# A change to a kernel

A Trainium2 kernel in raw Bass. Each change is traced through the code before it is run; then its result is given, and at the end why.

## The inputs

From the reference program:

~~~python
kernel_name = 'mk_prb_d1_jaxref_r8_040e68'
_drawn_inputs = setup_inputs
def setup_inputs(seed: int=0):
    np.random.seed(seed)
    _w = jnp.asarray
    def _L0_attn_setup():
        import jax, jax.numpy as jnp
        import numpy as np
        from jax import lax
        B, L, H = (2, 128, 256)
        E, N, TR, K = (512, 16, 128, 4)
        key = jax.random.key(seed)
        ks = jax.random.split(key, 10)
        s = lambda d: 1.0 / np.sqrt(d)
        return {'input_states': jax.random.normal(ks[0], (B, L, H), jnp.float32), 'W_in': jax.random.normal(ks[1], (H, 2 * E), jnp.float32) * s(H), 'conv_kernel': jax.random.normal(ks[2], (E, 1, K), jnp.float32) * s(K), 'conv_bias': jax.random.normal(ks[3], (E,), jnp.float32) * 0.01, 'W_x': jax.random.normal(ks[4], (E, TR + 2 * N), jnp.float32) * s(E), 'W_dt': jax.random.normal(ks[5], (TR, E), jnp.float32) * s(TR), 'b_dt': jax.random.normal(ks[6], (E,), jnp.float32) * 0.01, 'W_out': jax.random.normal(ks[7], (E, H), jnp.float32) * s(E), 'A_log': jax.random.uniform(ks[8], (E, N), jnp.float32, 0.0, 2.0), 'D': jax.random.normal(ks[9], (E,), jnp.float32)}
    _L0_attn_in = _L0_attn_setup()
    def _L0_ffn_setup():
        import jax, jax.numpy as jnp
        import numpy as np
        B, S, H, E, K, I = (2, 128, 256, 32, 8, 96)
        key = jax.random.key(seed)
        ks = jax.random.split(key, 5)
        scaled = lambda k, shp, fan: jax.random.normal(k, shp, jnp.float32) * fan ** (-0.5)
        return {'hidden_states': jax.random.normal(ks[0], (B, S, H), jnp.float32), 'router_w': scaled(ks[1], (E, H), H), 'w_gate': scaled(ks[2], (E, H, I), H), 'w_up': scaled(ks[3], (E, H, I), H), 'w_down': scaled(ks[4], (E, I, H), I)}
    _L0_ffn_in = _L0_ffn_setup()
    _d = {'L0_attn_input_states': _L0_attn_in['input_states'], 'L0_attn_W_in': _L0_attn_in['W_in'], 'L0_attn_conv_kernel': _L0_attn_in['conv_kernel'], 'L0_attn_conv_bias': _L0_attn_in['conv_bias'], 'L0_attn_W_x': _L0_attn_in['W_x'], 'L0_attn_W_dt': _L0_attn_in['W_dt'], 'L0_attn_b_dt': _L0_attn_in['b_dt'], 'L0_attn_W_out': _L0_attn_in['W_out'], 'L0_attn_A_log': _L0_attn_in['A_log'], 'L0_attn_D': _L0_attn_in['D'], 'L0_ffn_router_w': _L0_ffn_in['router_w'], 'L0_ffn_w_gate': _L0_ffn_in['w_gate'], 'L0_ffn_w_up': _L0_ffn_in['w_up'], 'L0_ffn_w_down': _L0_ffn_in['w_down']}
    _x0 = _d['L0_attn_input_states']
    _d['L0_attn_input_states'] = jax.random.normal(jax.random.fold_in(jax.random.key(seed), 1), (16, 256, 256), dtype=_x0.dtype)
    del _x0
    return _d
def setup_inputs(seed=0):
    import zlib
    import numpy as np
    out = dict(_drawn_inputs(seed))
    spreads = {}
    factors = {'L0_attn_conv_bias': 8.0, 'L0_attn_b_dt': 22.201}
    for name, (base, spread) in spreads.items():
        noise = np.random.default_rng([zlib.crc32(name.encode()), seed]).standard_normal(out[name].shape)
        drawn = base * np.exp(spread * noise) if base else spread * noise
        out[name] = jnp.asarray(drawn.astype(out[name].dtype))
    for name, factor in factors.items():
        out[name] = (out[name] * factor).astype(out[name].dtype)
    return out
~~~

## The kernel

This version passes the check below. Parts that the changes do not touch are left out, as marked.

~~~python
from contextlib import ExitStack
import concourse.bass as bass
from concourse import mybir
F32 = mybir.dt.float32
F32R = mybir.dt.float32r
ALU = mybir.AluOpType
ACT = mybir.ActivationFunctionType
AX_X = mybir.AxisListType.X
P = 128
def build(nc, x_d, w_in_d, conv_k_d, conv_b_d, w_x_d, w_dt_d, b_dt_d, w_out_d, a_log_d, d_d,
          router_d, w_gate_d, w_up_d, w_down_d, out_d):
    BLOCKS, T, H = x_d.shape
    E, NS = a_log_d.shape
    TAPS = conv_k_d.shape[2]
    R = w_dt_d.shape[0]
    X, _, U = w_gate_d.shape
    TT, HT, ET = T // P, H // P, E // P
    UT = X * U // P
    PAIRS = UT // 2
    TOPK = 8
    assert (TT, HT, ET, R, NS) == (2, 2, 4, P, 16) and BLOCKS % 2 == 0 and UT == 24
    HALVES = [2, 2, 1, 0, 2, 2, 2, 2, 2, 1, 1, 1, 2, 1, 1, 2]
    AHEAD, EARLY = 4, 2
    assert HALVES[0] == 2 and len(HALVES) == NS and sum(HALVES) == 2 * PAIRS
    def halves(s):
        return range(sum(HALVES[:s]), sum(HALVES[:s + 1]))
    PAIR_AT = [s for p in range(PAIRS) for s in range(NS) if 2 * p + 1 in halves(s)]
    def pairs_at(s, first):
        return [p for p in [PAIR_AT.index(s) + (EARLY if first else 0)] if p < PAIRS] if s in PAIR_AT else []
    FRONT = ["xnT", "hid0", "hid1", "logits", "weightsT", "low", "dt0", "dt1", "C"]
    STEP = {"xnT": 1, "hid0": 2, "hid1": 3, "logits": 4, "weightsT": 8, "low": 9, "dt0": 10, "dt1": 11, "C": 12}
    TAP_STEP = (5, 6)
    GATE_STEP = (13, 14)
    BY_SCALAR = [name for name in FRONT if name not in ("xnT", "logits")]
    NF, NA = len(FRONT), len(BY_SCALAR)
    BCH = 2
    CHUNKS = NS // BCH
    RING = 3
    WGROUPS = 4
    def pieces(p):
        found = []
        for t in range(2):
            at = (2 * p + t) * P
            for e in range(at // U, (at + P - 1) // U + 1):
                found.append((t, max(e * U - at, 0), min((e + 1) * U - at, P), e))
        return found
    assert all(len(pieces(p)) == 4 for p in range(PAIRS)) and PAIRS % RING == 0
    with ExitStack() as ctx:
        def sb(name, shape, dtype=F32):
            return ctx.enter_context(nc.sbuf_tensor(name, shape, dtype))
        def pb(name, shape):
            return ctx.enter_context(nc.psum_tensor(name, shape, F32))
        def sem(name):
            return ctx.enter_context(nc.semaphore(name))
        w_gate = [sb(f"w_gate_{x}", [P, HT, UT * P], F32R) for x in ("hi", "lo")]
        w_up = [sb(f"w_up_{x}", [P, HT, UT * P], F32R) for x in ("hi", "lo")]
        w_in = [sb(f"w_in_{x}", [P, HT, 2 * E], F32R) for x in ("hi", "lo")]
        router = [sb(f"router_{x}", [P, HT, X], F32R) for x in ("hi", "lo")]
        w_x = sb("w_x", [P, ET, R + 2 * NS])
        w_dt = sb("w_dt", [P, E])
        w_out = sb("w_out", [P, ET, H])
        ident = sb("ident", [P, P])
        neg_a = sb("neg_a", [P, ET, NS])
        conv_k = sb("conv_k", [P, ET, TAPS])
        conv_b = sb("conv_b", [P, ET])
        b_dt = sb("b_dt", [P, ET])
        d_quarter = sb("d_quarter", [P, ET])
        x_in = sb("x_in", [P, TT, H])
        stats = sb("stats", [P, TT, 6])
        moments = sb("moments", [P, TT, 2])
        var_eps = sb("var_eps", [P, TT])
        minus_half = sb("minus_half", [P, TT])
        eps = sb("eps", [P, TT])
# ... lines 74 to 87 left out
        PAD = TAPS - 1
# ... lines 89 to 96 left out
        b_rep = sb("b_rep", [P, 2, BCH, T])
        rw_rep = sb("rw_rep", [P, RING, 2, T])
        w_down = sb("w_down", [P, RING, 2, H])
        decay = sb("decay", [P, 2, ET, T])
        state = sb("state", [P, 2, ET, T])
        acc = sb("acc", [P, TT, E])
        moe = sb("moe", [P, RING, 2, T])
        res = sb("res", [P, TT, H])
        staging = [x.rearrange("p a b -> p (a b)") for x in (dt[:, 1, :, :], du2[:, 1, :, :], gate2[:, :, :], w_out[:, :, :])]
# ... lines 106 to 110 left out
        rw_dram = nc.dram_tensor("rw_dram", [2, X, T], F32).ap()
        b_dram = nc.dram_tensor("b_dram", [2, NS, T], F32).ap()
# ... lines 113 to 145 left out
        gate_read = sem("gate_read")
        conv_step = sem("conv_step")
        conv_tanh = sem("conv_tanh")
        u2_ready = sem("u2_ready")
        z_ready = sem("z_ready")
        soft_step = sem("soft_step")
        dt_ready = sem("dt_ready")
        du_ready = sem("du_ready")
        b_loaded = [sem(f"b_loaded{c}") for c in range(2)]
        rw_loaded = [sem(f"rw_loaded{m}") for m in range(RING)]
        w_down_loaded = [sem(f"w_down_loaded{m}") for m in range(RING)]
        decay_ready = sem("decay_ready")
        b_ready = sem("b_ready")
        scanned = sem("scanned")
        turned = sem("turned")
        added = sem("added")
        pair_filled = sem("pair_filled")
        pair_tanh = sem("pair_tanh")
        pair_mul = sem("pair_mul")
        pair_ready = sem("pair_ready")
        pair_used = sem("pair_used")
        y_turned = sem("y_turned")
        y_step = sem("y_step")
        y_ready = sem("y_ready")
        out_filled = sem("out_filled")
        res_loaded = sem("res_loaded")
        res_ready = sem("res_ready")
        stored = sem("stored")
        def wait_alone(eng, signal, value):
            if not isinstance(value, int):
                eng.wait_ge(started, 1)
            eng.wait_ge(signal, value)
        splits = [(w_in[0][:, k, :], w_in[1][:, k, :], w_in_d[k * P:(k + 1) * P, :]) for k in range(HT)]
        es, us = X // WGROUPS, X // WGROUPS * U
        for g in range(WGROUPS):
            for dst, src in ((w_gate, w_gate_d), (w_up, w_up_d)):
                for k in range(HT):
                    splits.append((dst[0][:, k, g * us:(g + 1) * us], dst[1][:, k, g * us:(g + 1) * us],
                                   src[g * es:(g + 1) * es, k * P:(k + 1) * P, :].rearrange("e p i -> p e i")))
        PER_STEP = [2, 0, 2, 0, 2, 0, 2, 2, 2, 2] + [0] * (NS - 10)
        IN_MAIN = [4]
        assert sum(PER_STEP) + sum(IN_MAIN) == len(splits)
        SPLIT_AT = [range(sum(PER_STEP[:s]), sum(PER_STEP[:s + 1])) for s in range(NS)]
        MAIN_SPLIT_AT = [range(sum(PER_STEP) + sum(IN_MAIN[:s]), sum(PER_STEP) + sum(IN_MAIN[:s + 1])) for s in range(NS)]
        EARLY_PAIR_STEP = (8, 10)
        def staged_part(k):
            return staging[k % len(staging)][:, 0:splits[k][0].shape[1]]
        def split_lo(eng, k):
            hi, lo, _ = splits[k]
            eng.wait_ge(split_hi, k + 1)
            eng.tensor_tensor(lo, staged_part(k), hi.bitcast(F32), ALU.subtract).then_inc(split[k % 2], 1)
        def wait_split(eng, count):
            for by in split:
                eng.wait_ge(by, count // 2)
        def first_pair(i, p=0):
            return isinstance(i, int) and i == 0 and p == 0
        def filled(i, name):
            return i * NF + FRONT.index(name) + 1
        def read_a(i, name):
            return i * NA + BY_SCALAR.index(name) + 1
        def blocks(eng, body):
            body(0, 0, True, False)
            with eng.Fori(0, (BLOCKS - 2) // 2) as g:
                body(2 * g + 1, 1, False, False)
                body(2 * g + 2, 0, False, False)
            body(BLOCKS - 1, 1, False, True)
        block = ctx.enter_context(nc.Block())
        @block.sync
        def _(sp):
            def tokens(dram, i):
                one = dram[i, :, :] if isinstance(i, int) else dram[bass.ds(i, 1), :, :].rearrange("o t h -> (o t) h")
                return one.rearrange("(c p) h -> p c h", p=P)
            def load_x(i):
                sp.dma_start(x_in[:, :, :], tokens(x_d, i)).then_inc(x_loaded, 16)
            def load_rw(q, p):
                for t, lo, hi, e in pieces(p):
                    sp.dma_start(rw_rep[lo:hi, p % RING, t, :], rw_dram[q, e:e + 1, :].broadcast_to([hi - lo, T])).then_inc(rw_loaded[p % RING], 16)
            def load_down(p, tiles=(0, 1)):
                for t in tiles:
                    rows = w_down_d.rearrange("e i h -> (e i) h")[(2 * p + t) * P:(2 * p + t + 1) * P, :]
                    sp.dma_start(w_down[:, p % RING, t, :], rows).then_inc(w_down_loaded[p % RING], 16)
            load_x(0)
            sp.dma_start(router_rows, router_d).then_inc(w_small_loaded, 16)
            sp.dma_start(neg_a[:, :, :], a_log_d.rearrange("(c p) n -> p c n", p=P)).then_inc(w_small_loaded, 16)
            sp.dma_start(conv_k[:, :, :], conv_k_d.rearrange("(c p) o k -> p c (o k)", p=P)).then_inc(w_small_loaded, 16)
            for dst, src in ((conv_b, conv_b_d), (b_dt, b_dt_d), (d_quarter, d_d)):
                sp.dma_start(dst[:, :], src.rearrange("(c p) -> p c", p=P), allow_slow_non_contiguous=True).then_inc(w_small_loaded, 16)
            for k, (hi, lo, src) in enumerate(splits):
                m = k % len(staging)
                if k >= len(staging):
                    sp.wait_ge(split[k % 2], (k - len(staging)) // 2 + 1)
                dst = staged_part(k)
                if len(src.shape) == 3:
                    dst = dst.rearrange("p (e i) -> p e i", e=es)
                sp.dma_start(dst, src).then_inc(staged[m], 16)
                if k == 13:
                    sp.wait_ge(front_filled, 1)
                    load_x(1)
                    sp.wait_ge(rw_stored, 16)
                    for p in range(2):
                        load_rw(0, p)
                    for p in range(RING):
                        load_down(p)
                if k == 1:
                    sp.dma_start(w_x[:, :, :], w_x_d.rearrange("(k p) e -> p k e", p=P)).then_inc(w_front_loaded, 16)
                    sp.dma_start(w_dt[:, :], w_dt_d).then_inc(w_front_loaded, 16)
            wait_split(sp, len(splits))
            sp.dma_start(w_out[:, :, :], w_out_d.rearrange("(k p) h -> p k h", p=P)).then_inc(w_late_loaded, 16)
            def store(i):
                wait_alone(sp, res_ready, i + 1)
                sp.dma_start(tokens(out_d, i), res[:, :, :]).then_inc(stored, 16)
            def residual(i, first):
                if not first:
                    wait_alone(sp, stored, i * 16)
                sp.dma_start(res[:, :, :], tokens(x_d, i)).then_inc(res_loaded, 16)
            def main(i, q, first, last, ahead):
                for p in range(PAIRS):
                    if p + 2 < PAIRS or not last:
                        if not (first and p == 0):
                            sp.wait_ge(pair_ready, i * PAIRS + p)
                        load_rw(q if p + 2 < PAIRS else 1 - q, (p + 2) % PAIRS)
                    if p == 1 and ahead:
                        sp.wait_ge(front_filled, filled(i + 1, "xnT"))
                        load_x(i + 2)
                    if p == 3 and not first:
                        store(i - 1)
                    if p == 5:
                        residual(i, first)
                    if (p + 2 < PAIRS or not last) and not (first and p == 0):
                        sp.wait_ge(pair_used, i * PAIRS + p)
                        load_down((p + 2) % PAIRS, (0,))
                        if p == 9 and not last:
                            sp.wait_ge(rw_stored, (i + 2) * 16)
                        load_down((p + 2) % PAIRS, (1,))
            main(0, 0, True, False, True)
            with sp.Fori(0, (BLOCKS - 2) // 2 - 1) as g:
                main(2 * g + 1, 1, False, False, True)
                main(2 * g + 2, 0, False, False, True)
            main(BLOCKS - 3, 1, False, False, True)
            main(BLOCKS - 2, 0, False, False, False)
            main(BLOCKS - 1, 1, False, True, False)
            store(BLOCKS - 1)
            sp.wait_ge(stored, BLOCKS * 16)
            sp.wait_ge(rw_stored, BLOCKS * 16)
            sp.wait_ge(b_stored, BLOCKS * 16)
        @block.gpsimd
        def _(pool):
            pool.memset(minus_half[:, :], -0.5).then_inc(started, 1)
            pool.memset(eps[:, :], 1e-5).then_inc(started, 1)
            pool.memset(ident[:, :], 0.0).then_inc(zeroed, 1)
            pool.memset(hp[:, :, :, 0:PAD], 0.0).then_inc(zeroed, 1)
            pool.wait_ge(zeroed, 1)
            pool.affine_select(out=ident[:, :], in_=ident[:, :], compare_op=ALU.not_equal, fill=1.0, base=0,
                               pattern=[[-1, P]], channel_multiplier=1).then_inc(ident_ready, 1)
            def norm(i):
                pool.wait_ge(started, 2)
                pool.wait_ge(moments_ready, i + 1)
                pool.tensor_tensor(var_eps[:, :], moments[:, :, 1], eps[:, :], ALU.add).then_inc(var_ready, 1)
                pool.wait_ge(var_ready, i + 1)
                pool.tensor_tensor(rstd[:, :], var_eps[:, :], minus_half[:, :], ALU.pow).then_inc(rstd_ready, 1)
            def step_input(i, q):
                pool.wait_ge(dt_ready, i + 1)
                pool.tensor_tensor(du2[:, q, :, :], u2[:, q, :, :], dt[:, q, :, :], ALU.mult).then_inc(du_ready, 1)
            def state_input(i, q, n, m):
                if n == 0:
                    pool.wait_ge(du_ready, i + 1)
                if n % BCH == 0:
                    c = n // BCH
                    pool.wait_ge(b_loaded[c % 2], (i * (CHUNKS // 2) + c // 2 + 1) * 16)
                if not (isinstance(i, int) and i == 0 and n < 2):
                    pool.wait_ge(turned, i * NS + n - 1)
                pool.tensor_tensor(state[:, m, :, :], du2[:, q, :, :],
                                   b_rep[:, n // BCH % 2, n % BCH, :][:, None, :].broadcast_to([P, ET, T]), ALU.mult).then_inc(b_ready, 1)
            def weigh(i, p):
                pool.wait_ge(rw_loaded[p % RING], (i * (PAIRS // RING) + p // RING + 1) * 4 * 16)
                pool.wait_ge(pair_mul, i * PAIRS + p + 1)
                pool.tensor_tensor(moe[:, p % RING, :, :], moe[:, p % RING, :, :], rw_rep[:, p % RING, :, :], ALU.mult).then_inc(pair_ready, 1)
            def tap_1(i, q):
                pool.wait_ge(z_ready, i + 1)
                pool.tensor_tensor(conv[:, q, :, :], conv[:, q, :, :], tmp[:, q, :, :], ALU.add).then_inc(conv_step, 1)
            def gated(i, q):
                pool.wait_ge(y_ready, 2 * i + 1)
                pool.tensor_tensor(u2[:, q, :, :], u2[:, q, :, :], gate2[:, :, :], ALU.mult).then_inc(y_ready, 1)
            norm(0)
            for k in range(1, sum(PER_STEP), 2):
                split_lo(pool, k)
                if k == 3:
                    tap_1(0, 0)
            for p in range(2):
                weigh(0, p)
            step_input(0, 0)
            pool.memset(decay[:, :, :, 0:1], 0.0).then_inc(zeroed, 1)
            state_input(0, 0, 0, 0)
            def main(i, q, first, last):
                for s in range(NS):
                    if s == 1:
                        if not first:
                            weigh(i, 0)
                            gated(i - 1, 1 - q)
                    if s < NS - 1:
                        state_input(i, q, s + 1, (s + 1) % 2)
                    elif not last:
                        state_input(i + 1, 1 - q, 0, 0)
                    if not last and s == 0:
                        norm(i + 1)
                    if first:
                        for k in MAIN_SPLIT_AT[s][1::2]:
                            split_lo(pool, k)
                    for p in pairs_at(s - 1, first):
                        if (s > 1 or first) and p < PAIRS - 1:
                            weigh(i, p)
                    if s == 0 and not first:
                        weigh(i - 1, PAIRS - 1)
                    if not last and s == 4:
                        tap_1(i + 1, 1 - q)
                    if not last and s == 14:
                        step_input(i + 1, 1 - q)
            blocks(pool, main)
            weigh(BLOCKS - 1, PAIRS - 1)
            gated(BLOCKS - 1, 1)
        @block.scalar
        def _(act):
            act.wait_ge(w_small_loaded, 6 * 16)
            act.activation(neg_a[:, :, :], neg_a[:, :, :], ACT.Exp).then_inc(a_exp, 1)
            act.wait_ge(router_turned, 1)
            act.activation(router[0][:, :, :], front_ps[:, 0, 0:HT * X].rearrange("p (k e) -> p k e", k=HT), ACT.Copy).then_inc(router_hi, 1)
            def load_b(q, c):
                src = b_dram[q, c * BCH:(c + 1) * BCH, :]
                act.dma_start(b_rep[:, c % 2, :, :], src[None, :, :].broadcast_to([P, BCH, T])).then_inc(b_loaded[c % 2], 16)
            def decays(i, q, n, m):
                if n == 0:
                    act.wait_ge(dt_ready, i + 1)
                if not (isinstance(i, int) and i == 0 and n < 2):
                    act.wait_ge(scanned, i * NS + n - 1)
                for e in range(ET):
                    last = act.activation(decay[:, m, e, 1:T], dt[:, q, e, 1:T], ACT.Exp, scale=neg_a[:, e, n:n + 1])
                last.then_inc(decay_ready, 1)
            def pair(i, p):
                act.wait_ge(pair_filled, i * PAIRS + p + 1)
                if not (isinstance(i, int) and i == 0 and p < RING):
                    act.wait_ge(pair_used, i * PAIRS + p - RING + 1)
                act.activation(moe[:, p % RING, :, :], pair_ps[:, p % 2, 0, :, :], ACT.Tanh, scale=0.5).then_inc(pair_tanh, 1)
            def front(name, i, q):
                act.wait_ge(front_filled, filled(i, name))
                if name == "xnT":
                    act.activation(xnT[0][:, q, :, :], front_ps[:, :, :], ACT.Copy).then_inc(xnT_hi, 1)
                elif name in ("hid0", "hid1"):
                    e = 2 * (name == "hid1")
                    if first_pair(i) and name == "hid0":
                        act.wait_ge(zeroed, 2)
                    act.activation(hp[:, q, e:e + 2, PAD:], front_ps[:, :, :], ACT.Copy).then_inc(front_read_a, 1)
                elif name == "weightsT":
                    act.activation(rwT, front_ps[0:X, 0, :], ACT.Copy).then_inc(front_read_a, 1)
                    act.wait_ge(front_read_a, read_a(i, name))
                    act.dma_start(rw_dram[q, :, :], rwT).then_inc(rw_stored, 16)
                elif name == "low":
                    act.wait_ge(rw_stored, (i + 1) * 16)
                    act.activation(low[:, :], front_ps[:, 0, :], ACT.Copy, scale=0.5)
                    if not first_pair(i):
                        act.wait_ge(b_stored, i * 16)
                    act.activation(bcT[:, :], front_ps[0:2 * NS, 1, :], ACT.Copy, scale=0.5).then_inc(front_read_a, 1)
                    act.wait_ge(front_read_a, read_a(i, name))
                    act.dma_start(b_dram[q, :, :], bcT[0:NS, :]).then_inc(b_stored, 16)
                elif name == "C":
                    act.activation(c_tok[:, q, :, :], front_ps[:, 0, 0:TT * 2 * NS].rearrange("p (t n) -> p t n", t=TT),
                                   ACT.Copy, scale=0.25).then_inc(front_read_a, 1)
                elif name in ("dt0", "dt1"):
                    e = 2 * (name == "dt1")
                    for j in range(2):
                        last = act.activation(conv[:, q, e + j, :], front_ps[:, j, :], ACT.Identity, bias=b_dt[:, e + j:e + j + 1])
                    last.then_inc(front_read_a, 1)
            def gate(i, half):
                act.wait_ge(gate_filled, 2 * i + half + 1)
                if half == 0 and not first_pair(i):
                    act.wait_ge(y_ready, 2 * i)
                act.activation(gate2[:, 2 * half:2 * half + 2, :], front_ps[:, :, :], ACT.Tanh, scale=0.5).then_inc(gate_tanh, 1)
            def router_exp(i):
                act.wait_ge(lmax_ready, i * 2 + 2)
                act.activation(expl[:, :, :], logit[:, :, :], ACT.Exp).then_inc(expl_ready, 1)
            def conv_first(i, q):
                act.wait_ge(front_read_a, read_a(i, "hid1"))
                for e in range(ET):
                    act.activation(tmp[:, q, e, :], hp[:, q, e, 1:1 + T], ACT.Copy, scale=conv_k[:, e, 1:2])
                for e in range(ET):
                    last = act.activation(conv[:, q, e, :], hp[:, q, e, 0:T], ACT.Identity, bias=conv_b[:, e:e + 1], scale=conv_k[:, e, 0:1])
                last.then_inc(z_ready, 1)
            def conv_silu(i, q):
                act.wait_ge(conv_step, i * 3 + 3)
                act.activation(tmp[:, q, :, :], conv[:, q, :, :], ACT.Tanh, scale=0.5).then_inc(conv_tanh, 1)
            def minus_abs_exp(i, q):
                act.wait_ge(front_read_a, read_a(i, "dt1"))
                act.activation(tmp[:, q, :, :], conv[:, q, :, :], ACT.Abs).then_inc(soft_step, 1)
                act.wait_ge(soft_step, 3 * i + 1)
                act.activation(tmp[:, q, :, :], tmp[:, q, :, :], ACT.Exp, scale=-1.0).then_inc(soft_step, 1)
            def softplus(i, q):
                act.wait_ge(soft_step, 3 * i + 2)
                act.activation(tmp[:, q, :, :], tmp[:, q, :, :], ACT.Ln, bias=1.0).then_inc(soft_step, 1)
            def split_part_hi(k):
                act.wait_ge(staged[k % len(staging)], (k // len(staging) + 1) * 16)
                act.activation(splits[k][0], staged_part(k), ACT.Copy).then_inc(split_hi, 1)
            def first_state(i, q):
                if not (isinstance(i, int) and i == 0):
                    act.wait_ge(y_turned, i)
                for c in range(TT):
                    act.wait_ge(turned, i * NS + 1)
                    last = act.activation(acc[:, c, :], turn_ps[:, c, :], ACT.Copy, scale=c_tok[:, q, c, NS:NS + 1])
                last.then_inc(added, 1)
# ... lines 453 to 466 left out
            for s in range(NS):
                front_at(s, 0, 0)
                for k in SPLIT_AT[s]:
                    split_part_hi(k)
                if s in EARLY_PAIR_STEP:
                    pair(0, EARLY_PAIR_STEP.index(s))
            act.wait_ge(b_stored, 16)
            for c in range(2):
# ... lines 475 to 477 left out
            def main(i, q, first, last):
                for s in range(NS):
                    if s < NS - 1:
                        decays(i, q, s + 1, (s + 1) % 2)
                    elif not last:
                        decays(i + 1, 1 - q, 0, 0)
                    for p in pairs_at(s, first):
                        pair(i, p)
                    if s == 1:
                        first_state(i, q)
                    if first:
                        for k in MAIN_SPLIT_AT[s]:
                            split_part_hi(k)
                        if s == 3:
                            wait_split(act, len(splits))
                    if not last:
                        front_at(s, i + 1, 1 - q)
                    if s in GATE_STEP:
                        gate(i, GATE_STEP.index(s))
                    c = (s - 1) // BCH
                    if s % BCH == 1 and (c + 2 < CHUNKS or not last):
                        if c + 2 == CHUNKS:
                            wait_alone(act, b_stored, (i + 2) * 16)
                        act.wait_ge(b_ready, i * NS + (c + 1) * BCH)
                        load_b(q if c + 2 < CHUNKS else 1 - q, (c + 2) % CHUNKS)
            blocks(act, main)
        @block.vector
        def _(dve):
# ... lines 506 to 511 left out
            def norm(i):
                dve.wait_ge(x_loaded, (i + 1) * 16)
                for c in range(TT):
                    last = dve.bn_stats(stats[:, c, :], x_in[:, c, :])
                last.then_inc(stats_ready, 1)
                wait_alone(dve, stats_ready, i + 1)
                for c in range(TT):
                    last = dve.bn_aggr(moments[:, c, :], stats[:, c, :])
                last.then_inc(moments_ready, 1)
            def normed(i):
                dve.wait_ge(rstd_ready, i + 1)
                for c in range(TT):
                    last = dve.tensor_scalar(x_in[:, c, :], x_in[:, c, :], moments[:, c, 0:1], rstd[:, c:c + 1],
                                             ALU.subtract, ALU.mult)
                last.then_inc(xn_ready, 1)
            def turned_lo(i, q):
                dve.wait_ge(xnT_hi, i + 1)
                dve.tensor_tensor(xnT[1][:, q, :, :], front_ps[:, :, :], xnT[0][:, q, :, :].bitcast(F32), ALU.subtract).then_inc(front_read_v, 1)
            def logits(i):
                ps = front_ps[:, 0, 0:TT * X].rearrange("p (t e) -> p t e", t=TT)
                dve.wait_ge(front_filled, filled(i, "logits"))
                dve.tensor_reduce(lmax[:, :], ps, AX_X, ALU.max).then_inc(lmax_ready, 1)
                dve.wait_ge(lmax_ready, 2 * i + 1)
                dve.tensor_tensor(logit[:, :, :], ps, lmax[:, :, None].broadcast_to([P, TT, X]), ALU.subtract).then_inc(lmax_ready, 1)
# ... lines 536 to 553 left out
            def gate(i, half):
                dve.wait_ge(gate_tanh, 2 * i + half + 1)
                g = gate2[:, 2 * half:2 * half + 2, :]
                dve.scalar_tensor_tensor(out=g, in0=g, scalar=1.0, in1=front_ps[:, :, :], op0=ALU.add, op1=ALU.mult).then_inc(gate_read, 1)
            def taps(i, q, k):
                dve.wait_ge(conv_step, 3 * i + k - 1)
                for e in range(ET):
                    last = dve.scalar_tensor_tensor(out=conv[:, q, e, :], in0=hp[:, q, e, k:k + T], scalar=conv_k[:, e, k:k + 1],
                                                    in1=conv[:, q, e, :], op0=ALU.mult, op1=ALU.add)
                last.then_inc(conv_step, 1)
            def silu(i, q):
                dve.wait_ge(conv_tanh, i + 1)
                dve.scalar_tensor_tensor(out=u2[:, q, :, :], in0=tmp[:, q, :, :], scalar=1.0, in1=conv[:, q, :, :],
                                         op0=ALU.add, op1=ALU.mult).then_inc(u2_ready, 1)
            def steps(i, q):
                dve.wait_ge(soft_step, 3 * i + 3)
                dve.scalar_tensor_tensor(out=dt[:, q, :, :], in0=conv[:, q, :, :], scalar=0.0, in1=tmp[:, q, :, :],
                                         op0=ALU.max, op1=ALU.add).then_inc(dt_ready, 1)
            def scan(i, n, m):
                dve.wait_ge(decay_ready, i * NS + n + 1)
                dve.wait_ge(b_ready, i * NS + n + 1)
                h = state[:, m, :, :].rearrange("p e t -> p (e t)")
                dve.tensor_tensor_scan(h, decay[:, m, :, :].rearrange("p e t -> p (e t)"), h, 0.0,
                                       ALU.mult, ALU.add).then_inc(scanned, 1)
            def add_state(i, q, n):
                for c in range(TT):
                    dve.wait_ge(turned, i * NS + n + 1)
                    scale = c_tok[:, q, c, NS + n:NS + n + 1]
                    dve.wait_ge(added, i * NS + n)
                    last = dve.scalar_tensor_tensor(out=acc[:, c, :], in0=turn_ps[:, c, :], scalar=scale,
                                                    in1=acc[:, c, :], op0=ALU.mult, op1=ALU.add)
                last.then_inc(added, 1)
            def pair(i, p):
                dve.wait_ge(pair_tanh, i * PAIRS + p + 1)
                m = moe[:, p % RING, :, :]
                dve.scalar_tensor_tensor(out=m, in0=m, scalar=1.0, in1=pair_ps[:, p % 2, 0, :, :],
                                         op0=ALU.add, op1=ALU.mult).then_inc(y_step, 1)
                dve.wait_ge(y_step, i * PAIRS + p + 1)
                dve.tensor_tensor(m, m, pair_ps[:, p % 2, 1, :, :], ALU.mult).then_inc(pair_mul, 1)
            def gated_sum(i, q):
                dve.wait_ge(y_turned, i + 1)
                for e in range(ET):
                    last = dve.scalar_tensor_tensor(out=u2[:, q, e, :], in0=u2[:, q, e, :], scalar=d_quarter[:, e:e + 1],
                                                    in1=turn_ps[:, e // 2, (e % 2) * T:(e % 2 + 1) * T], op0=ALU.mult, op1=ALU.add)
                last.then_inc(y_ready, 1)
            def total(i):
                dve.wait_ge(out_filled, i + 1)
                dve.wait_ge(res_loaded, (i + 1) * 16)
                dve.tensor_tensor(res[:, :, :], res[:, :, :], out_ps[:, :, :], ALU.add).then_inc(res_ready, 1)
            def front_at(s, i, q):
                if s == 0:
                    normed(i)
                if s == 1:
                    turned_lo(i, q)
                if s == 5:
                    logits(i)
                if s == 7:
                    route(i)
                if s in TAP_STEP:
                    taps(i, q, 2 + TAP_STEP.index(s))
                if s == 8:
                    silu(i, q)
                if s == 13:
                    steps(i, q)
            norm(0)
            for s in range(NS):
                front_at(s, 0, 0)
                for k in SPLIT_AT[s][0::2]:
                    split_lo(dve, k)
                if s in EARLY_PAIR_STEP:
                    pair(0, EARLY_PAIR_STEP.index(s))
            def main(i, q, first, last):
                for s in range(NS):
                    if s - 1 in GATE_STEP:
                        gate(i, GATE_STEP.index(s - 1))
                    if s == 1:
                        if not first:
                            pair(i, 0)
                            gated_sum(i - 1, 1 - q)
                    scan(i, s, s % 2)
                    if s == 0 and not last:
                        norm(i + 1)
                    if s > 1:
                        add_state(i, q, s - 1)
                    elif s == 0 and not first:
                        add_state(i - 1, 1 - q, NS - 1)
                    for p in pairs_at(s - 1, first):
                        if (s > 1 or first) and p < PAIRS - 1:
                            pair(i, p)
                    if s == 0 and not first:
                        pair(i - 1, PAIRS - 1)
                    if not last:
                        front_at(s, i + 1, 1 - q)
                    if first:
                        for k in MAIN_SPLIT_AT[s][0::2]:
                            split_lo(dve, k)
                    if s == 2 and not first:
                        total(i - 1)
            blocks(dve, main)
            end = BLOCKS - 1
            pair(end, PAIRS - 1)
            add_state(end, 1, NS - 1)
            gated_sum(end, 1)
            total(end)
        @block.tensor
        def _(pe):
            pe.wait_ge(ident_ready, 1)
            pe.wait_ge(w_small_loaded, 6 * 16)
            for k in range(HT):
                last = pe.transpose(front_ps[:, 0, k * X:(k + 1) * X], router_rows[:, k * P:(k + 1) * P], ident[0:X, 0:X])
            last.then_inc(router_turned, 1)
            def split_product(out, w, x, start=True, stop=True):
                terms = [(k, a, b) for k in range(HT) for a, b in ((0, 0), (0, 1), (1, 0))]
                for at, (k, a, b) in enumerate(terms):
                    last = pe.matmul(out, w(a, k), x(b, k), start=(at == 0), stop=(at == len(terms) - 1))
                return last
            def front(name, i, q):
                if name == "xnT":
                    if first_pair(i):
                        pe.wait_ge(router_ready, 1)
                    elif not (isinstance(i, int) and i == 1):
                        pe.wait_ge(gate_read, 2 * (i - 1))
                    pe.wait_ge(xn_ready, i + 1)
                    for h in range(HT):
                        for c in range(TT):
                            last = pe.transpose(front_ps[:, h, c * P:(c + 1) * P], x_in[:, c, h * P:(h + 1) * P], ident[:, :])
                elif name == "logits":
                    pe.wait_ge(front_read_a, read_a(i, "hid1"))
                    for c in range(TT):
                        last = split_product(front_ps[:, 0, c * X:(c + 1) * X], lambda a, k: xnT[a][:, q, k, c * P:(c + 1) * P],
                                             lambda b, k: router[b][:, k, :])
                elif name in ("hid0", "hid1"):
                    if name == "hid0":
                        pe.wait_ge(front_read_v, i + 1)
                        if first_pair(i):
                            wait_split(pe, HT)
                    else:
                        pe.wait_ge(front_read_a, read_a(i, "hid0"))
                    for j in range(2):
                        m = 2 * (name == "hid1") + j
                        last = split_product(front_ps[:, j, :], lambda a, k: w_in[a][:, k, m * P:(m + 1) * P],
                                             lambda b, k: xnT[b][:, q, k, :])
                elif name == "weightsT":
                    pe.wait_ge(rw_ready, i + 1)
                    for c in range(TT):
                        last = pe.transpose(front_ps[0:X, 0, c * P:(c + 1) * P], rw[:, c, :], ident[:, :])
                elif name == "low":
                    pe.wait_ge(front_read_a, read_a(i, "weightsT"))
                    if first_pair(i):
                        pe.wait_ge(w_front_loaded, 2 * 16)
                    pe.wait_ge(u2_ready, i + 1)
                    for e in range(ET):
                        last = pe.matmul(front_ps[:, 0, :], w_x[:, e, 0:R], u2[:, q, e, :], start=(e == 0), stop=(e == ET - 1))
                    for e in range(ET):
                        last = pe.matmul(front_ps[0:2 * NS, 1, :], w_x[:, e, R:R + 2 * NS], u2[:, q, e, :],
                                         start=(e == 0), stop=(e == ET - 1))
                elif name == "C":
                    pe.wait_ge(front_read_a, read_a(i, "dt1"))
                    for c in range(TT):
                        last = pe.matmul(front_ps[:, 0, c * 2 * NS:(c + 1) * 2 * NS], bcT[:, c * P:(c + 1) * P],
                                         ident[0:2 * NS, 0:2 * NS], start=True, stop=True)
                elif name in ("dt0", "dt1"):
                    pe.wait_ge(front_read_a, read_a(i, "low" if name == "dt0" else "dt0"))
                    for j in range(2):
                        m = 2 * (name == "dt1") + j
                        last = pe.matmul(front_ps[:, j, :], w_dt[:, m * P:(m + 1) * P], low[:, :], start=True, stop=True)
                last.then_inc(front_filled, 1)
            def gate(i, q, half, last):
                if half == 0:
                    if not last:
                        pe.wait_ge(front_read_a, read_a(i + 1, "C"))
                    else:
                        pe.wait_ge(gate_read, 2 * i)
                else:
                    pe.wait_ge(gate_read, 2 * i + 1)
                for j in range(2):
# ... lines 730 to 733 left out
            def turn(i, n, m):
                pe.wait_ge(scanned, i * NS + n + 1)
                if n > 0:
                    pe.wait_ge(added, i * NS + n)
                elif not (isinstance(i, int) and i == 0):
                    pe.wait_ge(y_ready, 2 * i - 1)
                for c in range(TT):
                    for e in range(ET):
                        last = pe.transpose(turn_ps[:, c, e * P:(e + 1) * P], state[:, m, e, c * P:(c + 1) * P], ident[:, :])
                last.then_inc(turned, 1)
            def turn_y(i):
                pe.wait_ge(added, (i + 1) * NS)
                for e in range(ET):
                    for c in range(TT):
                        at = (e % 2) * T + c * P
                        last = pe.transpose(turn_ps[:, e // 2, at:at + P], acc[:, c, e * P:(e + 1) * P], ident[:, :])
                last.then_inc(y_turned, 1)
            def pair_in(i, q, p, which):
                if isinstance(i, int) and i == 0:
                    group = (2 * p + 1) * WGROUPS // UT
                    wait_split(pe, HT + (group + 1) * 2 * HT)
                if which == 0 and not (isinstance(i, int) and i == 0 and p < 2):
                    pe.wait_ge(pair_mul, i * PAIRS + p - 1)
                for j in range(2):
                    t = 2 * p + j
                    last = split_product(pair_ps[:, p % 2, which, j, :], lambda a, k: (w_gate, w_up)[which][a][:, k, t * P:(t + 1) * P],
                                         lambda b, k: xnT[b][:, q, k, :])
                if which == 1:
                    last.then_inc(pair_filled, 1)
            def pair_out(i, p):
                pe.wait_ge(w_down_loaded[p % RING], (i * (PAIRS // RING) + p // RING + 1) * 2 * 16)
                pe.wait_ge(pair_ready, i * PAIRS + p + 1)
                if p == 0 and not first_pair(i):
                    pe.wait_ge(res_ready, i)
                for j in range(2):
                    for c in range(TT):
                        last = pe.matmul(out_ps[:, c, :], moe[:, p % RING, j, c * P:(c + 1) * P], w_down[:, p % RING, j, :],
                                         start=(p == 0 and j == 0 and c == 0), stop=False, skip_group_check=True)
                last.then_inc(pair_used, 1)
            def project_y(i, q):
                if isinstance(i, int) and i == 0:
                    pe.wait_ge(w_late_loaded, 16)
                pe.wait_ge(y_ready, 2 * i + 2)
                for e in range(ET):
                    for c in range(TT):
                        last = pe.matmul(out_ps[:, c, :], u2[:, q, e, c * P:(c + 1) * P], w_out[:, e, :],
                                         start=False, stop=(e == ET - 1), skip_group_check=True)
                last.then_inc(out_filled, 1)
            for name in FRONT:
                front(name, 0, 0)
                for h in {"logits": (0, 1), "low": (2,), "dt0": (3,), "C": range(4, 2 * AHEAD)}.get(name, ()):
                    pair_in(0, 0, h // 2, h % 2)
            def main(i, q, first, last):
                for s in range(NS):
                    if s == 0 and not first:
                        turn(i - 1, NS - 1, 1)
                    if s > 2:
                        turn(i, s - 1, (s - 1) % 2)
                    for h in halves(s):
                        p, which = h // 2 + (EARLY if first else 0), h % 2
                        if p < PAIRS and not (first and p < AHEAD):
                            pair_in(i, q, p, which)
                        if which == 1 and 2 <= p < PAIRS:
                            pair_out(i, p - 2)
                        elif which == 1 and not first:
                            pair_out(i - 1, PAIRS - 2 + p)
                        if s == 1 and h == min(halves(1)) and not first:
                            turn_y(i - 1)
                    if s in (1, 2):
                        turn(i, s - 1, (s - 1) % 2)
                    if s == 2 and not first:
                        project_y(i - 1, 1 - q)
                    for name in FRONT:
                        if not last and STEP[name] == s:
                            front(name, i + 1, 1 - q)
                    if s in GATE_STEP:
                        gate(i, q, GATE_STEP.index(s), last)
            blocks(pe, main)
            end = BLOCKS - 1
            turn(end, NS - 1, 1)
            pair_out(end, PAIRS - 2)
            pair_out(end, PAIRS - 1)
            turn_y(end)
            project_y(end, 1)
_INS = ['L0_attn_input_states', 'L0_attn_W_in', 'L0_attn_conv_kernel', 'L0_attn_conv_bias', 'L0_attn_W_x',
        'L0_attn_W_dt', 'L0_attn_b_dt', 'L0_attn_W_out', 'L0_attn_A_log', 'L0_attn_D', 'L0_ffn_router_w',
        'L0_ffn_w_gate', 'L0_ffn_w_up', 'L0_ffn_w_down']
def kernel(**inputs):
    import numpy as _np
    import concourse.bacc as _bacc
    from concourse import mybir as _mybir
    from concourse.bass_utils import run_bass_kernel_spmd as _run
    nc = _bacc.Bacc("TRN2", target_bir_lowering=False, num_devices=1)
    arrays, args = {}, []
    for name in _INS:
        a = _np.ascontiguousarray(inputs[name])
        arrays[f"in_{name}_dram"] = a
        args.append(nc.dram_tensor(f"in_{name}_dram", a.shape, _mybir.dt.from_np(a.dtype), kind="ExternalInput").ap())
    shape = inputs['L0_attn_input_states'].shape
    args.append(nc.dram_tensor("out_0_dram", shape, _mybir.dt.float32, kind="ExternalOutput").ap())
    build(nc, *args)
    r = _run(nc, [arrays], core_ids=[0])
    return r.results[0]["out_0_dram"]
~~~

## The check

Each version is built for the chip and then run in the instruction-level simulator with its race detector on. The run must end, and the outputs must be finite and agree with the reference within bounds. A version can fail by a data race, a semaphore race, a deadlock, NaN or inf, wrong values, a read of memory that it has not written, or a refusal by the build. The simulator fills memory that was never written with NaN and refuses most reads of bytes that still belong to an earlier tile.

## Change 1, to the kernel above

~~~diff
--- before.py
+++ after.py
@@ -20,13 +20,13 @@
     TOPK = 8
     assert (TT, HT, ET, R, NS) == (2, 2, 4, P, 16) and BLOCKS % 2 == 0 and UT == 24
     HALVES = [2, 2, 1, 0, 2, 2, 2, 2, 2, 1, 1, 1, 2, 1, 1, 2]
-    AHEAD, EARLY = 4, 2
+    AHEAD, EARLY = 4, 3
+    assert NS == 2 * (PAIRS - AHEAD) and EARLY == AHEAD - 1
     assert HALVES[0] == 2 and len(HALVES) == NS and sum(HALVES) == 2 * PAIRS
-    def halves(s):
-        return range(sum(HALVES[:s]), sum(HALVES[:s + 1]))
-    PAIR_AT = [s for p in range(PAIRS) for s in range(NS) if 2 * p + 1 in halves(s)]
+    def halves(s, first=False):
+        return range(2 * AHEAD + s, 2 * AHEAD + s + 1) if first else range(sum(HALVES[:s]), sum(HALVES[:s + 1]))
     def pairs_at(s, first):
-        return [p for p in [PAIR_AT.index(s) + (EARLY if first else 0)] if p < PAIRS] if s in PAIR_AT else []
+        return [EARLY] if first and s == 0 else [h // 2 for h in halves(s, first) if h % 2 == 1] if s >= 0 else []
     FRONT = ["xnT", "hid0", "hid1", "logits", "weightsT", "low", "dt0", "dt1", "C"]
     STEP = {"xnT": 1, "hid0": 2, "hid1": 3, "logits": 4, "weightsT": 8, "low": 9, "dt0": 10, "dt1": 11, "C": 12}
     TAP_STEP = (5, 6)
@@ -187,7 +187,7 @@
         assert sum(PER_STEP) + sum(IN_MAIN) == len(splits)
         SPLIT_AT = [range(sum(PER_STEP[:s]), sum(PER_STEP[:s + 1])) for s in range(NS)]
         MAIN_SPLIT_AT = [range(sum(PER_STEP) + sum(IN_MAIN[:s]), sum(PER_STEP) + sum(IN_MAIN[:s + 1])) for s in range(NS)]
-        EARLY_PAIR_STEP = (8, 10)
+        EARLY_PAIR_STEP = (8, 10, 13)
         def staged_part(k):
             return staging[k % len(staging)][:, 0:splits[k][0].shape[1]]
         def split_lo(eng, k):
@@ -242,9 +242,8 @@
                     sp.wait_ge(front_filled, 1)
                     load_x(1)
                     sp.wait_ge(rw_stored, 16)
-                    for p in range(2):
+                    for p in range(RING):
                         load_rw(0, p)
-                    for p in range(RING):
                         load_down(p)
                 if k == 1:
                     sp.dma_start(w_x[:, :, :], w_x_d.rearrange("(k p) e -> p k e", p=P)).then_inc(w_front_loaded, 16)
@@ -260,9 +259,8 @@
                 sp.dma_start(res[:, :, :], tokens(x_d, i)).then_inc(res_loaded, 16)
             def main(i, q, first, last, ahead):
                 for p in range(PAIRS):
-                    if p + 2 < PAIRS or not last:
-                        if not (first and p == 0):
-                            sp.wait_ge(pair_ready, i * PAIRS + p)
+                    if (p + 2 < PAIRS or not last) and not (first and p == 0):
+                        sp.wait_ge(pair_ready, i * PAIRS + p)
                         load_rw(q if p + 2 < PAIRS else 1 - q, (p + 2) % PAIRS)
                     if p == 1 and ahead:
                         sp.wait_ge(front_filled, filled(i + 1, "xnT"))
@@ -331,11 +329,12 @@
                 split_lo(pool, k)
                 if k == 3:
                     tap_1(0, 0)
-            for p in range(2):
+            for p in range(EARLY - 1):
                 weigh(0, p)
             step_input(0, 0)
             pool.memset(decay[:, :, :, 0:1], 0.0).then_inc(zeroed, 1)
             state_input(0, 0, 0, 0)
+            weigh(0, EARLY - 1)
             def main(i, q, first, last):
                 for s in range(NS):
                     if s == 1:
@@ -352,7 +351,7 @@
                         for k in MAIN_SPLIT_AT[s][1::2]:
                             split_lo(pool, k)
                     for p in pairs_at(s - 1, first):
-                        if (s > 1 or first) and p < PAIRS - 1:
+                        if s > 1 or first:
                             weigh(i, p)
                     if s == 0 and not first:
                         weigh(i - 1, PAIRS - 1)
@@ -638,7 +637,7 @@
                     elif s == 0 and not first:
                         add_state(i - 1, 1 - q, NS - 1)
                     for p in pairs_at(s - 1, first):
-                        if (s > 1 or first) and p < PAIRS - 1:
+                        if s > 1 or first:
                             pair(i, p)
                     if s == 0 and not first:
                         pair(i - 1, PAIRS - 1)
@@ -783,19 +782,20 @@
                 front(name, 0, 0)
                 for h in {"logits": (0, 1), "low": (2,), "dt0": (3,), "C": range(4, 2 * AHEAD)}.get(name, ()):
                     pair_in(0, 0, h // 2, h % 2)
+            for p in range(AHEAD - 2):
+                pair_out(0, p)
             def main(i, q, first, last):
                 for s in range(NS):
                     if s == 0 and not first:
                         turn(i - 1, NS - 1, 1)
                     if s > 2:
                         turn(i, s - 1, (s - 1) % 2)
-                    for h in halves(s):
-                        p, which = h // 2 + (EARLY if first else 0), h % 2
-                        if p < PAIRS and not (first and p < AHEAD):
-                            pair_in(i, q, p, which)
-                        if which == 1 and 2 <= p < PAIRS:
+                    for h in halves(s, first):
+                        p, which = h // 2, h % 2
+                        pair_in(i, q, p, which)
+                        if which == 1 and p >= 2:
                             pair_out(i, p - 2)
-                        elif which == 1 and not first:
+                        elif which == 1:
                             pair_out(i - 1, PAIRS - 2 + p)
                         if s == 1 and h == min(halves(1)) and not first:
                             turn_y(i - 1)
~~~

### Trace

1. Hunks in order.
- Constants: EARLY 2→3; new assert; `halves(s, first)` gives one half-pair per step in block 0; PAIR_AT goes; `pairs_at` is rewritten. These index `pair_ps`, `moe`, `rw_rep`, `w_down`.
- `EARLY_PAIR_STEP` gains 13: scalar and vector run pair(0,2) before main.
- Sync, k == 13: `load_rw(0, p)` for p = 0..2, interleaved with `load_down`.
- Sync main: first block, p = 0 loads nothing.
- Pool prologue: `weigh(0, 2)` after `state_input(0, 0, 0, 0)`.
- Pool and vector: the guard `p < PAIRS - 1` is gone.
- Tensor: `pair_out(0, 0)` and `(0, 1)` before main; the main loop uses the new halves and drops its guards.

2. Asserts and index coverage. UT = 24, so PAIRS = 12. NS = 16 = 2*(12-4), and 3 = 4-1. In block 0 step s yields h = 8+s: s=0 gives p=4 which 0, s=1 gives p=4 which 1, s=15 gives p=11 which 1. The prologue fills h = 0..7. All 24 halves occur once, in order.

3. Is each pair handled once by scalar? Early: 0, 1, 2 at steps 8, 10, 13. Main: `pairs_at(0, True)` = [3], s=1 gives 4, s=3 gives 5, s=15 gives 11. Twelve, so `pair_filled` targets match. The conditional expression parses as [EARLY], else the list if s >= 0, else [], so s = -1 is empty.

4. Does removing `p < PAIRS - 1` duplicate pair 11? Vector and pool call `pairs_at(s - 1, ...)`, whose argument reaches only 14. In block 0, 14 is even and gives [], 13 gives pair 10. In later blocks the cumulative HALVES put h = 21 at step 14 (pair 10) and h = 23 at step 15 (pair 11). Pair 11 is thus reached only by the s == 0 line of the next block, or for the last block by the calls after `blocks`. Pair 0 of later blocks stays excluded by `s > 1 or first`, and s == 1 handles it. Every count stays at twelve per block.

5. Tensor outputs. The prologue gives outs 0 and 1; block 0 gives p-2 = 2..9 at s = 1, 3, ..., 15. Block 1 then runs `pair_out(i - 1, PAIRS - 2 + p)` with p = 0 at s = 0 and p = 1 at s = 1, outs 10 and 11. In block 0 p >= 4 always, so the elif never takes i-1. The only start=True in the block is in `pair_out(0, 0)`, first in its bank; the later ones accumulate.

6. Can scalar's early pair(0,2) hang? It waits `pair_filled` 3. PE fills h = 4, 5 right after front "C", with `wait_split` 6 and `pair_mul` >= 1 from vector's early step 8. "C" needs the dt1 read, an earlier scalar job by STEP. The body of `front_at` on scalar is left out (partly), but this fill needs nothing from steps 13 on. Vector's pair(0,2) follows `steps`, which needs `soft_step` 3 from scalar; scalar's pair(0,2) does not need vector's step 13, so no cycle forms wherever softplus sits.

7. Prologue `pair_out`. `(0, 0)` waits `w_down_loaded[0]` 32 and `pair_ready` 1; `(0, 1)` waits `pair_ready` 2. Pool reaches weigh(0,0) and (0,1) after its split loop, without PE's main. They need `pair_mul` 1 and 2 (vector steps 8 and 10) and `rw_loaded` 64, loaded at k == 13 after `rw_stored` 16. That sync point follows DMA k = 13, so splits 0..13 can be staged. Splits 14..17 wait on split counts 6, 6, 7, 7, all from prologue splits. No circular wait.

8. Pool's `weigh(0, 2)`: `rw_loaded[2]` needs (0+0+1)*64; `pieces(2)` is four DMAs of 16, issued at k == 13. `pair_mul` 3 comes from vector before main. It follows state_input, whose `b_loaded` comes from scalar's prologue loads, so it delays nothing it depends on. The decay memset keeps its place before state_input.

9. Main s=0, s=1. Scalar s=0 pair(0,3) waits `pair_filled` 4 and `pair_used` 1, both given before PE's main. Only then come splits 14..17, which sync's `wait_split(sp, 18)` needs; their prerequisites do not include sync's main. PE s=0 `pair_in(0, 4, 0)` waits `pair_mul` 3, done, so `pair_ps` slot 0 has been read by pair 2's multiply before reuse. PE s=1 finishes pair 4, then `pair_out(0, 2)` with `pair_ready` 3 from pool's prologue, then turn 0 and front xnT(1). Pool s=1 weigh(0,3) needs `rw_loaded[0]` 128: sync p=1 issues that load before it waits for `front_filled` 10.

10. Steps 2 and 3. PE s=2 `pair_in(0, 5, 0)` waits `pair_mul` 4, given by vector s=1, which itself needs scan 1 and tanh 4 from scalar s=0. PE turn 1 needs `added` 1 from scalar's `first_state`, after turn 0. PE s=3 `pair_out(0, 3)` needs `w_down_loaded[0]` 64: sync p=1, after `pair_used` 1 and xnT(1), both past. Pool s=2 weigh(0,4) needs the load of sync p=2, behind the same xnT(1).

11. Middle trip, p = 8. PE s=8 waits `pair_mul` 7: vector pair 6 at s=6. Scalar s=9 pair(0,8) waits `pair_used` 6: out 5 at PE s=7. PE s=9 out 6 waits `pair_ready` 7: pool s=6. For p = 9, `wait_split` asks (19*4)//24 = 3, so all 18, split at s=0. Each of these dependences points to an earlier step.

12. Last trip and handoff. Scalar s=15 pair(0,11) waits `pair_filled` 12 and `pair_used` 9 (out 8 at PE s=13). PE block 1 s=0 `pair_in(1, 0, 0)` waits `pair_mul` 11, vector s=14. At s=1 it wants 12, vector's block 1 s=0 pair(0,11), whose preceding `add_state` needs PE's turn 15, first in block 1.

13. Are the ring slots overwritten early or miscounted? `load_rw` of p+2 waits `pair_ready` p, so weigh p-1, the slot's last reader, is done; `load_down` waits `pair_used` p likewise. Slot 2 receives pairs 2, 5, 8, 11 once each: the dropped p = 0 load equals the added early one. Slot 0's block-1 target is 5*64, matching pairs 0, 3, 6, 9 and the next 0. Each slot has its own semaphore, as the Trainium skill's "DMA: Bandwidth & Descriptors" asks for in-flight transfers. Source `rw_dram[1]` is guarded by `rw_stored` 32 at p = 9.

14. Longer use of `xnT[:, 0]` up to s=15: block 2 rewrites it only after PE's transposes in block 1 s=1, following in `front_filled`. The Trainium skill's "PSUM — Partial Sum Buffer" states that matmuls complete in program order, so those reads are over.

15. Weighing. No operand, shape or allocation changed; counts, ring reuse and prologue waits all close. The riskiest new access is `pair_in(0, 4, 0)` rewriting `pair_ps` slot 0 at s=0, closed by `pe.wait_ge(pair_mul, i * PAIRS + p - 1)`, with value 3 supplied before vector's main. The forecast is that the version passes; what remains is the left-out part of `front_at`.

Verdict before the run: it passes the check (chance of passing: 93 in 100).

### Result

The version passed the check.

## Why change 1 passed

A near version deadlocked:

~~~text
DeadlockException: Deadlock detected!
simulate(): machine quiescent with 47 timeline(s) still parked — deadlock:
  core 0 I-111: parked on SemWait { wait: SyncWait { sync_type: semaphore, id: 108, ant_name: Some("split_by_vector"), wait_mode: sem_ge_imm, wait_value: Some(9), wait_reg: None }, receive_overhead_ns: 0 }
  core 0 I-1537: parked on SemWait { wait: SyncWait { sync_type: semaphore, id: 156, ant_name: Some("turned"), wait_mode: sem_ge_imm, wait_value: Some(1), wait_reg: None }, receive_overhead_ns: 8 }
[cut]
~~~

From that version to this one:

~~~diff
--- before.py
+++ after.py
@@ -243,7 +243,6 @@
                     load_x(1)
                     sp.wait_ge(rw_stored, 16)
-                    for p in range(2):
+                    for p in range(RING):
                         load_rw(0, p)
-                    for p in range(RING):
                         load_down(p)
                 if k == 1:
@@ -261,7 +260,6 @@
             def main(i, q, first, last, ahead):
                 for p in range(PAIRS):
-                    if p + 2 < PAIRS or not last:
-                        if not (first and p == 0):
-                            sp.wait_ge(pair_ready, i * PAIRS + p)
+                    if (p + 2 < PAIRS or not last) and not (first and p == 0):
+                        sp.wait_ge(pair_ready, i * PAIRS + p)
                         load_rw(q if p + 2 < PAIRS else 1 - q, (p + 2) % PAIRS)
                     if p == 1 and ahead:
~~~

The new pool prologue call `weigh(0, EARLY - 1)` is the weak place. It waits for `rw_loaded[2]` to reach 64 before pool enters main. `for p in range(RING): load_rw(0, p)` inside `if k == 13` issues those four DMAs before sync's `wait_split(sp, len(splits))`. Sync main then skips p = 0, so pair 2 is loaded once and the counts hold.

The near version loaded only pairs 0 and 1 early and pair 2 at p = 0 of sync main, behind that split wait. Pool, parked in `weigh(0, 2)`, never reaches `norm(1)` or splits 15 and 17. Vector stops in `normed(1)` on `rstd_ready` 2, before splits 14 and 16. `split_by_vector` stays at 7. The printed wait for 9 is likely sync's. Tensor stops at `pair_out(0, 2)` for `pair_ready` 3, before turn 0, so the `turned` wait for 1 is likely scalar's `first_state`.

The original kernel also loaded pair 2 late, but its pool prologue weighed only pairs 0 and 1. The rule comes from the code: a load must not sit behind a wait that its consumer's later work satisfies. The message confirms the two parked waits, while the rest of the cycle is read from the code.

On a chip. No chip run of this version is shown, and a pass in the simulator leaves that open.

The trace in hindsight. The forecast was right. Step 8 decided it: it placed the four DMAs for `rw_loaded[2]` at k == 13, and step 13 showed that the dropped p = 0 load keeps the count. Step 9 noted that splits 14 to 17 precede sync's `wait_split`, but left out that vector's share also needs pool's `norm(1)`, which stands behind `weigh(0, 2)`.

Step 6 rested partly on the left-out part of `front_at`, and step 8's `b_loaded` claim on left-out scalar prologue lines. The pass settles those doubts for the simulator only.

To carry over. When a prologue consumes one more ring slot, check that its load is issued before any wait on the loading queue that needs work the consumer, or an engine waiting on it, does only afterwards. Then check that the old load of that slot is dropped so the counts stay exact.
